# A change to a kernel

A Trainium2 kernel in raw Bass. Each change is traced through the code before it is run; then its result is given, and at the end why.

## The inputs

From the reference program:

~~~python
kernel_name = 'mk_seq_preln_d1_jaxref_r4_1eb070'
_drawn_inputs = setup_inputs
def setup_inputs(seed: int=0):
    np.random.seed(seed)
    _w = jnp.asarray
    def _L0_attn_setup():
        import jax, jax.numpy as jnp
        import numpy as np
        import math
        B, N, E, D = (4, 2048, 256, 64)
        key = jax.random.key(seed)
        kx, kq, kk, kv, ko = jax.random.split(key, 5)
        x = jax.random.normal(kx, (B, N, E), dtype=jnp.float32)
        wq = jnp.sign(jax.random.normal(kq, (D, E), dtype=jnp.float32)) / math.sqrt(E)
        wk = jnp.sign(jax.random.normal(kk, (D, E), dtype=jnp.float32)) / math.sqrt(E)
        wv = jnp.sign(jax.random.normal(kv, (D, E), dtype=jnp.float32)) / math.sqrt(E)
        wo = jnp.sign(jax.random.normal(ko, (E, D), dtype=jnp.float32)) / math.sqrt(D)
        return {'x': x, 'wq': wq, 'wk': wk, 'wv': wv, 'wo': wo}
    _L0_attn_in = _L0_attn_setup()
    def _L0_ffn_setup():
        import jax, jax.numpy as jnp
        import numpy as np
        from jax import lax
        H = 256
        E = 8
        E_MLP = E - 4
        TOP_K = 2
        I = 128
        KC = 4
        SHARED_SCALE = 1.0
        key = jax.random.key(seed)
        ks = jax.random.split(key, 8)
        B, S = (4, 1024)
        s_h = 1.0 / np.sqrt(H)
        s_i = 1.0 / np.sqrt(I)
        return {'hidden_states': jax.random.normal(ks[0], (B, S, H), dtype=jnp.float32), 'Wr': jax.random.normal(ks[1], (H, E), dtype=jnp.float32) * s_h, 'router_bias': jnp.zeros((E,), dtype=jnp.float32), 'Wg': jax.random.normal(ks[2], (E_MLP, H, I), dtype=jnp.float32) * s_h, 'Wu': jax.random.normal(ks[3], (E_MLP, H, I), dtype=jnp.float32) * s_h, 'Wd': jax.random.normal(ks[4], (E_MLP, I, H), dtype=jnp.float32) * s_i, 'conv_w': jax.random.normal(ks[5], (KC, 1, H), dtype=jnp.float32) * (1.0 / np.sqrt(KC)), 'conv_b': jnp.zeros((H,), dtype=jnp.float32)}
    _L0_ffn_in = _L0_ffn_setup()
    _d = {'L0_attn_x': _L0_attn_in['x'], 'L0_attn_wq': _L0_attn_in['wq'], 'L0_attn_wk': _L0_attn_in['wk'], 'L0_attn_wv': _L0_attn_in['wv'], 'L0_attn_wo': _L0_attn_in['wo'], 'L0_ffn_Wr': _L0_ffn_in['Wr'], 'L0_ffn_router_bias': _L0_ffn_in['router_bias'], 'L0_ffn_Wg': _L0_ffn_in['Wg'], 'L0_ffn_Wu': _L0_ffn_in['Wu'], 'L0_ffn_Wd': _L0_ffn_in['Wd'], 'L0_ffn_conv_w': _L0_ffn_in['conv_w'], 'L0_ffn_conv_b': _L0_ffn_in['conv_b']}
    _x0 = _d['L0_attn_x']
    _d['L0_attn_x'] = jax.random.normal(jax.random.fold_in(jax.random.key(seed), 1), (8, 2048, 256), dtype=_x0.dtype)
    del _x0
    return _d
def setup_inputs(seed=0):
    import zlib
    import numpy as np
    out = dict(_drawn_inputs(seed))
    spreads = {'L0_ffn_router_bias': (0.0, 0.8), 'L0_ffn_conv_b': (0.0, 0.8)}
    factors = {'L0_ffn_Wr': 8.0,
     'L0_ffn_Wg': 8.0,
     'L0_ffn_Wu': 8.0,
     'L0_ffn_Wd': 8.0,
     'L0_ffn_conv_w': 8.0}
    for name, (base, spread) in spreads.items():
        noise = np.random.default_rng([zlib.crc32(name.encode()), seed]).standard_normal(out[name].shape)
        drawn = base * np.exp(spread * noise) if base else spread * noise
        out[name] = jnp.asarray(drawn.astype(out[name].dtype))
    for name, factor in factors.items():
        out[name] = (out[name] * factor).astype(out[name].dtype)
    return out
~~~

## The kernel

This version passes the check below. Parts that the changes do not touch are left out, as marked.

~~~python
import math
from contextlib import ExitStack
import concourse.bass as bass
from concourse import mybir
F32 = mybir.dt.float32
F32R = mybir.dt.float32r
U32 = mybir.dt.uint32
ALU = mybir.AluOpType
ACT = mybir.ActivationFunctionType
AXX = mybir.AxisListType.X
P = 128
LAG = {"I": -1, "L": 0, "A": 1, "Q": 2, "X": 4, "B": 5, "R": 6, "C": 7, "Y": 8}
UNROLL = 4
HEAD = 7
EPS_LN = 1e-5
EPS_W = 1e-9
ABSENT = -3.0e38
TAKEN = -2.0e38
class Step:
    def __init__(self, r, s, groups):
        self.r, self.s, self.groups = r, s, groups
    def on(self, stage):
        return 0 <= UNROLL * self.r + self.s - LAG[stage] < self.groups
    def was_on(self, stage):
        return 0 <= UNROLL * self.r + self.s - 1 - LAG[stage] < self.groups
    def later(self, stage, n):
        return UNROLL * self.r + self.s - LAG[stage] >= n
    def first(self, stage):
        return (self.s - LAG[stage]) % UNROLL == 0
    def last(self, stage):
        return (self.s - LAG[stage]) % UNROLL == UNROLL - 1
    def group(self, stage):
        return UNROLL * self.r + (self.s - LAG[stage])
    def slot(self, stage, n):
        return (self.s - LAG[stage]) % n
    def before(self, stage, per=1, extra=0):
        n = UNROLL * self.r + self.s - LAG[stage]
        return per * min(max(n, 0), self.groups) + extra
    def uses(self, stage, n, per=1, extra=0):
        k = (self.s - LAG[stage]) // n
        return self.r * (UNROLL // n * per) + (k * per + extra)
    def chains(self, per=1, extra=0):
        k = (self.s - LAG["B"] - 1) // UNROLL + 1
        return per * min(max(self.r + k, 0), self.groups // UNROLL) + extra
    def chain(self):
        return self.first("B") and self.on("B")
    def drain(self):
        return self.on("C") and not self.on("A") and not self.chain()
def at(stage, group, groups):
    return Step(0, group + LAG[stage], groups)
GU_BANK = [k % 3 for k in range(8)]
def program(nc, x, wq, wkT, wvT, woT, wr, rbias, wg, wu, wd, convwb, cw_rows, out):
    T, H = x.shape
    D = wq.shape[0]
    NE = wr.shape[1]
    EM, _, I = wg.shape
    KC = convwb.shape[1] - 1
    HC = H // P
    TG = 4
    GT = TG * P
    NG = T // GT
    SCALE = math.sqrt(3.0 / D)
    assert D == 64 and I == P and HC == 2 and NG % UNROLL == 0
    ROUNDS = (NG + max(LAG.values())) // UNROLL
# ... lines 65 to 67 left out
    with ctx:
        def sb(name, shape, dt=F32):
            return ctx.enter_context(nc.sbuf_tensor(name, shape, dt))
        def bank(name):
            return ctx.enter_context(nc.psum_tensor(name, [P, 512], F32))
        def sem(name):
            return ctx.enter_context(nc.semaphore(name))
        wq_sb = sb("wq_sb", [D, H])
        wq2 = sb("wq2", [P, HC, 2 * D], F32R)
        wkT_sb = sb("wkT_sb", [P, HC, D])
        wvT_sb = sb("wvT_sb", [P, HC, D])
        woT_sb = sb("woT_sb", [D, H])
        wr_sb = sb("wr_sb", [P, HC, NE])
        wgu_hi = sb("wgu_hi", [P, 2, EM, HC, I], F32R)
        wgu_lo = sb("wgu_lo", [P, 2, EM, HC, I], F32R)
        wd_hi = sb("wd_hi", [P, EM, H], F32R)
        wd_lo = sb("wd_lo", [P, EM, H], F32R)
        conv_w = sb("conv_w", [P, HC, KC + 1])
        bias8 = sb("bias8", [P, NE])
        ident = sb("ident", [P, P])
        one_e = sb("one_e", [P, TG * NE])
        eps_ln = sb("eps_ln", [P, TG])
        zero4 = sb("zero4", [P, TG])
        half_neg = sb("half_neg", [P, TG])
        inv_e = sb("inv_e", [P, TG * NE])
# ... lines 93 to 110 left out
        mv2 = sb("mv2", [P, TG, 2])
        negm2 = sb("negm2", [P, TG])
        rstd2 = sb("rstd2", [P, 2, TG])
        shift2 = sb("shift2", [P, 2, TG])
        x2 = sb("x2", [P, 2, TG, H])
        PAD = KC - 1
        x2T = sb("x2T", [P, 2, HC, PAD + GT])
        x2T_hi = sb("x2T_hi", [P, 2, HC, GT], F32R)
        x2T_lo = sb("x2T_lo", [P, 2, HC, GT], F32R)
        logits = sb("logits", [P, TG * NE])
        enx = sb("enx", [P, TG * NE])
        den = sb("den", [P, TG * NE])
        score = sb("score", [P, TG, NE])
        biased = sb("biased", [P, TG, NE + 6])
        top8 = sb("top8", [P, TG, 8])
        two8 = sb("two8", [P, TG, 8])
        marked = sb("marked", [P, TG, NE + 6])
        raw = sb("raw", [P, TG, NE])
        wsum = sb("wsum", [P, TG])
# ... lines 130 to 152 left out
        ps_sh = [bank(f"ps_sh{k}") for k in range(2)]
# ... lines 154 to 188 left out
        veps2 = sem("veps2")
        rstd2_ready = sem("rstd2_ready")
        shift2_ready = sem("shift2_ready")
        x2_ready = sem("x2_ready")
        x2T_done = sem("x2T_done")
        x2T_ready = sem("x2T_ready")
        x2Thi_ready = sem("x2Thi_ready")
        x2Tlo_ready = sem("x2Tlo_ready")
        halo_ready = sem("halo_ready")
        router_done = sem("router_done")
        logits_ready = sem("logits_ready")
        enx_ready = sem("enx_ready")
        den_ready = sem("den_ready")
        rt = sem("rt")
        cw_ready = sem("cw_ready")
        cwT_done = sem("cwT_done")
        cwT_ready = sem("cwT_ready")
        gu_done = sem("gu_done")
        gate_ready = sem("gate_ready")
        gatew_ready = sem("gatew_ready")
# ... lines 209 to 223 left out
        CT = HC * PAD
        N_CONST = 8
        N_LOADS = 6 + 2 * EM + 1
        RT = 7 + 2 * TG
        NSPLIT = 3
        def steps(body):
            for n in range(HEAD, ROUNDS * UNROLL):
                body(Step(n // UNROLL, n % UNROLL, NG))
# ... lines 232 to 234 left out
            def load_x(st):
                if st.later("I", 4):
                    sp.wait_ge(xn_ready, st.before("I", TG, -3 * TG))
                sp.dma_start(xa[:, st.slot("I", 4)], x_rows[:, bass.ds(st.group("I") * TG, TG), :])\
                    .then_inc(xa_loaded[st.slot("I", 4)], 16)
            def load_acc(st):
                k = st.slot("X", 4)
                if st.later("X", 4):
                    sp.wait_ge(out_stored[k], st.uses("X", 4, 32))
                sp.dma_start(acc[:, k], x_rows[:, bass.ds(st.group("X") * TG, TG), :])\
                    .then_inc(acc_loaded[k], 16)
            def spread_weights(st):
                k = st.slot("R", 2)
                rows = cw_rows[bass.ds(st.group("R"), 1)]
                sp.wait_ge(cwT_ready, st.before("R", 1, 1))
                sp.dma_start(rows.rearrange("a e (t n) -> (a e t) n", t=TG), cwT[:, :]).then_inc(cw_stored, 16)
                sp.wait_ge(cw_stored, st.before("R", 16, 16))
                if st.before("R") < 2:
                    sp.wait_ge(whi_ready, NSPLIT)
                    sp.wait_ge(wlo_ready, NSPLIT)
                for e in range(EM):
                    sp.dma_start(cwb[:, k, e], rows[0, e].partition_broadcast(P)).then_inc(cwb_loaded[k][e], 16)
# ... lines 257 to 295 left out
        def _(pe):
            def three(dst, a_hi, a_lo, b_hi, b_lo, start, stop):
                nc.tensor.matmul(dst, a_hi, b_hi, start=start, stop=False, skip_group_check=True)
                nc.tensor.matmul(dst, a_hi, b_lo, start=False, stop=False, skip_group_check=True)
                return nc.tensor.matmul(dst, a_lo, b_hi, start=False, stop=stop, skip_group_check=True)
            def gate_up(st, k):
                e, w = divmod(k, 2)
                q = st.slot("C", 2)
                if k == 0:
                    pe.wait_ge(x2Tlo_ready, st.before("C", HC, HC))
                if k >= 3:
                    ke, kw = divmod(k - 3, 2)
                    pe.wait_ge((gate_ready, hid_ready)[kw], st.before("C", EM, ke + 1))
                else:
                    ke, kw = divmod((6, 7, 5)[k], 2)
                    if k == 2 and st.was_on("Q"):
                        pe.wait_ge(qlo_ready, st.before("Q"))
                    elif st.later("C", 1):
                        pe.wait_ge((gate_ready, hid_ready)[kw], st.before("C", EM, ke + 1 - EM))
                for c in range(HC):
                    last = three(ps_gu[GU_BANK[k]][:, :], wgu_hi[:, w, e, c], wgu_lo[:, w, e, c],
                                 x2T_hi[:, q, c], x2T_lo[:, q, c], c == 0, c == HC - 1)
                last.then_inc(gu_done, 1)
            def down(st, stage, e):
                pe.wait_ge(hidlo_ready[e % 2], st.before(stage, EM // 2, e // 2 + 1))
                q = e % 2
                for h in range(2):
                    for k in range(2):
                        tok = slice((2 * h + k) * P, (2 * h + k + 1) * P)
                        last = three(ps_y[h][:, k * H:(k + 1) * H], hid_hi[:, q, tok], hid_lo[:, q, tok],
                                     wd_hi[:, e], wd_lo[:, e], False, e == EM - 1)
                    if h == 0 and e == EM - 1:
                        last.then_inc(y_done, 1)
                last.then_inc(down_done, 1)
            def conv_transpose(st):
                pe.wait_ge(conv_ready, st.before("C", CT, CT))
                if st.later("C", 1):
                    pe.wait_ge(out_ready, st.before("C", 2))
                for h in range(2):
                    for k in range(2):
                        t = 2 * h + k
                        for c in range(HC):
                            at = k * H + c * P
                            last = nc.tensor.matmul(ps_y[h][:, at:at + P], conv[:, c, t * P:(t + 1) * P],
                                                    ident[:, :], is_transpose=True, start=(at == 0), stop=False,
                                                    skip_group_check=True)
                last.then_inc(conv_moved, 1)
            def gram_matrix(st):
                pe.wait_ge(xn_ready, st.before("A", TG, TG))
# ... lines 345 to 347 left out
                for t in range(TG):
# ... lines 349 to 352 left out
                    last = nc.tensor.matmul(ps_gram[:, H:H + P], xn[:, q, t, P:H], xn[:, q, t, P:H],
                                            start=False, stop=stop, skip_group_check=True)
                last.then_inc(gram_done, 1)
            def xn_transpose(st, c):
                pe.wait_ge(xn_ready, st.before("A", TG, TG))
                g = st.before("A")
                if g >= HEAD - 2:
                    if c == 1 and st.on("R"):
                        pe.wait_ge(cwT_ready, st.before("R", 1, 1))
                    elif st.on("B"):
                        pe.wait_ge(x1_ready, st.before("B", 2, 2 - c))
                    else:
                        pe.wait_ge(xnTlo_ready, st.before("A", HC, c - 1))
                elif g == 2:
                    if c == 0:
                        pe.wait_ge(logits_ready, 1)
                    else:
                        pe.wait_ge(x2Tlo_ready, HC)
                elif g > 0:
                    pe.wait_ge(xnTlo_ready, st.before("A", HC, c - 1))
                for t in range(TG):
                    last = nc.tensor.transpose(ps_sh[c][:, t * P:(t + 1) * P],
                                               xn[:, st.slot("A", 4), t, c * P:(c + 1) * P], ident[:, :])
                last.then_inc(xnT_done, 1)
            def x2_transpose(st, c):
                if st.before("R") == 0:
                    pe.wait_ge(x1_ready, 4 - c)
                elif st.was_on("A"):
                    pe.wait_ge(xnTlo_ready, st.before("A", HC, c - 1))
                elif c == 0:
                    pe.wait_ge(x1_ready, st.before("B", 2))
                else:
                    pe.wait_ge(cwT_ready, st.before("R"))
                for t in range(TG):
                    if c == 0:
                        pe.wait_ge(x2_ready, st.before("R", TG, t + 1))
                    last = nc.tensor.transpose(ps_sh[c][:, t * P:(t + 1) * P],
                                               x2[:, st.slot("R", 2), t, c * P:(c + 1) * P], ident[:, :])
                last.then_inc(x2T_done, 1)
            def router(st):
                pe.wait_ge(x2T_ready, st.before("R", HC, HC))
                pe.wait_ge(x2Tlo_ready, st.before("R", HC, 1))
                b, q = ps_sh[0], st.slot("R", 2)
                for t in range(TG):
                    for c in range(HC):
                        last = nc.tensor.matmul(b[:, t * NE:(t + 1) * NE],
                                                x2T[:, q, c, PAD + t * P:PAD + (t + 1) * P], wr_sb[:, c],
                                                start=(c == 0), stop=(c == HC - 1))
                last.then_inc(router_done, 1)
            def wq_transpose():
                pe.wait_ge(wq_loaded, 16)
                for c in range(HC):
                    last = nc.tensor.transpose(ps_gu[0][:, c * D:(c + 1) * D], wq_sb[:, c * P:(c + 1) * P],
                                               ident[0:D, 0:D])
                last.then_inc(wqT_done, 1)
            def q_project(st):
                if st.before("Q") == 0:
                    pe.wait_ge(wqlo_out, 1)
# ... lines 411 to 416 left out
                for c in range(HC):
                    nc.tensor.matmul(ps_gu[2][:, :], wq2[:, c], xnT_hi[:, q, c], start=(c == 0), stop=False,
                                     skip_group_check=True)
                    last = nc.tensor.matmul(ps_gu[2][:, :], wq2[:, c], xnT_lo[:, q, c], start=False,
                                            stop=(c == HC - 1), skip_group_check=True)
                last.then_inc(q_done, 1)
            def attention(st, h):
                if h == 0 and st.chain():
                    pe.wait_ge(flo_out, st.chains(1, 1))
                if st.before("B") == 0:
                    pe.wait_ge(xnTlo_ready, 2 * HC - h)
                elif st.before("B") == 1:
                    pe.wait_ge(x1_ready, 1 + h)
                elif h == 0:
                    pe.wait_ge(x2Tlo_ready, st.before("R", HC, HC))
                else:
                    pe.wait_ge(logits_ready, st.before("R", 1, 1))
                if h == 0:
                    pe.wait_ge(qhi_ready, st.before("B", 2, 2))
                    pe.wait_ge(qlo_ready, st.before("B", 1, 1))
                b, q = ps_sh[1 - h], st.slot("B", 4)
                for k in range(2):
                    tok = slice((2 * h + k) * P, (2 * h + k + 1) * P)
                    at = slice(k * H, (k + 1) * H)
                    nc.tensor.matmul(b[:, at], q1[:, q, tok], f1[:, :], start=True, stop=False, skip_group_check=True)
                    last = nc.tensor.matmul(b[:, at], q2[:, q, tok], f2[:, :], start=False, stop=True,
                                            skip_group_check=True)
                last.then_inc(attn_done, 1)
            def weights_transpose(st):
                pe.wait_ge(cw_ready, st.before("R", 1, 1))
                if st.before("R") == 0:
                    pe.wait_ge(xnTlo_ready, 5 * HC)
                elif st.on("B"):
                    pe.wait_ge(x1_ready, st.before("B", 2, 1))
                else:
                    pe.wait_ge(x2Tlo_ready, st.before("R", HC, HC))
                nc.tensor.transpose(ps_sh[1][0:EM * TG, 0:P],
                                    cw[:, st.slot("R", 2), 0:EM].rearrange("p e t -> p (e t)"), ident[:, :])\
                    .then_inc(cwT_done, 1)
            def chain_gramT(st):
                pe.wait_ge(gram_out, st.chains(1, 1))
                nc.tensor.transpose(ps_gram[:, 0:P], gram[:, 1], ident[:, :]).then_inc(gramT_done, 1)
            def chain_p1(st):
                pe.wait_ge(gramT_out, st.chains(1, 1))
                for m, blocks in enumerate((((0, 0), (3, 1)), ((1, 0), (2, 1)))):
                    for n, (b, c) in enumerate(blocks):
                        last = nc.tensor.matmul(ps_gram[:, m * D:(m + 1) * D], gram[:, b], wvT_sb[:, c],
                                                start=(n == 0), stop=(n == len(blocks) - 1))
                last.then_inc(p1_done, 1)
            def chain_et(st):
                pe.wait_ge(p1_out, st.chains(1, 1))
                for c in range(HC):
                    last = nc.tensor.matmul(ps_gram[0:D, 0:D], p1[:, c], wkT_sb[:, c], start=(c == 0),
                                            stop=(c == HC - 1))
                last.then_inc(et_done, 1)
            def chain_f(st):
                nc.tensor.matmul(ps_gram[:, 0:H], et[:, :, :].rearrange("v a k -> v (a k)"), woT_sb[:, :],
                                 start=True, stop=True).then_inc(f_done, 1)
            def head():
                pe.wait_ge(ident_ready, 1)
# ... lines 477 to 492 left out
                q_project(at("Q", 1, NG))
                for n in range(2):
                    attention(at("B", n, NG), 0)
                    attention(at("B", n, NG), 1)
                gram_matrix(at("A", 4, NG))
                r = at("R", 0, NG)
                x2_transpose(r, 0)
                x2_transpose(r, 1)
                router(r)
                xn_transpose(at("A", 2, NG), 0)
                xn_transpose(at("A", 2, NG), 1)
                xn_transpose(at("A", 3, NG), 0)
                xn_transpose(at("A", 3, NG), 1)
                q_project(at("Q", 2, NG))
                gram_matrix(at("A", 5, NG))
                xn_transpose(at("A", 4, NG), 0)
                xn_transpose(at("A", 4, NG), 1)
                q_project(at("Q", 3, NG))
                pe.wait_ge(wlo_ready, NSPLIT)
# ... lines 512 to 518 left out
            def body(st):
# ... lines 520 to 536 left out
                    gate_up(st, 2)
                if m_on:
                    chain_et(st)
                if r_on:
                    router(st)
                if m_on:
                    pe.wait_ge(et_out, st.chains(2, 2))
                if c_on:
                    gate_up(st, 3)
                if m_on:
                    chain_f(st)
                if b_on and drain:
                    attention(st, 0)
                if c_on:
                    gate_up(st, 4)
                if b_on and drain:
                    attention(st, 1)
                if c_on:
                    conv_transpose(st)
# ... lines 556 to 582 left out
        def _(act):
            def copy(dst, src, scale=1.0):
                return nc.scalar.activation(dst, src, ACT.Copy, scale=scale)
            def silu(st, e):
                act.wait_ge(gu_done, st.before("C", 2 * EM, 2 * e + 1))
                if st.later("C", 1) or e > 1:
                    act.wait_ge(hid_ready, st.before("C", EM, e - 1))
                nc.scalar.activation(gate[:, e % 2], ps_gu[GU_BANK[2 * e]][:, :], ACT.Silu)\
                    .then_inc(gate_ready, 1)
            def hid_high(st, e):
                act.wait_ge(hid_ready, st.before("C", EM, e + 1))
                if st.later("C", 1) or e > 1:
                    act.wait_ge(down_done, st.before("C", EM, e - 1))
                copy(hid_hi[:, e % 2], hid[:, e % 2]).then_inc(hidhi_ready, 1)
            def x2T_out(st, c):
                act.wait_ge(x2T_done, st.before("R", HC, c + 1))
                q = st.slot("R", 2)
                if c == 0:
                    if st.later("R", 1):
                        act.wait_ge(halo_ready, st.before("R"))
                    if st.later("R", 2):
                        act.wait_ge(conv_ready, st.before("R", CT, -CT))
                        act.wait_ge(gu_done, st.before("R", 2 * EM, -2 * EM))
                copy(x2T[:, q, c, PAD:PAD + GT], ps_sh[c][:, :]).then_inc(x2T_ready, 1)
                copy(x2T_hi[:, q, c], ps_sh[c][:, :]).then_inc(x2Thi_ready, 1)
            def chain_copy(st, done, count, pairs, out_sem, scale=1.0):
                act.wait_ge(done, count)
                for dst, src in pairs:
                    copy(dst, src, scale).then_inc(out_sem, 1)
            def split_weights():
                act.wait_ge(w_loaded, 16 * N_LOADS)
                copy(wgu_hi[:, 0].rearrange("p e c i -> p (e c i)"), wg_st.rearrange("p e c i -> p (e c i)"))\
                    .then_inc(whi_ready, 1)
                copy(wgu_hi[:, 1].rearrange("p e c i -> p (e c i)"), wu_st.rearrange("p e c i -> p (e c i)"))\
                    .then_inc(whi_ready, 1)
                copy(wd_hi[:, :, :], wd_st).then_inc(whi_ready, 1)
            def wq_high():
                act.wait_ge(wqT_done, 1)
                copy(wq2[:, :, 0:D], ps_gu[0][:, 0:HC * D].rearrange("p (c d) -> p c d", c=HC)).then_inc(wqhi_out, 1)
            def q_high(st):
                act.wait_ge(q_done, st.before("Q", 1, 1))
                k = st.slot("Q", 4)
                if st.later("Q", 4):
                    act.wait_ge(attn_done, st.before("Q", 2, -6))
                copy(q1[:, k], ps_gu[2][:, :]).then_inc(qhi_ready, 1)
                act.wait_ge(qhi_ready, st.before("Q", 2, 1))
                copy(q2[D:P, k], q1[0:D, k].bitcast(F32)).then_inc(qhi_ready, 1)
            def xnT_high(st, c):
                act.wait_ge(xnT_done, st.before("A", HC, c + 1))
                copy(xnT_hi[:, st.slot("A", 2), c], ps_sh[c][:, :]).then_inc(xnThi_ready, 1)
            def norm1(st):
                q, f = st.slot("L", 4), st.slot("L", 2)
                act.wait_ge(shift1_ready, st.before("L", 1, 1))
                if st.later("L", 4):
                    act.wait_ge(gram_done, st.before("L", 1, -3))
                    act.wait_ge(xnT_done, st.before("L", HC, -3 * HC))
                for t in range(TG):
                    nc.scalar.activation(xn[:, q, t], xa[:, q, t], ACT.Identity, bias=shift1[:, f, t:t + 1],
                                         scale=rstd1[:, f, t:t + 1]).then_inc(xn_ready, 1)
            def norm2(st):
                q = st.slot("B", 2)
                act.wait_ge(shift2_ready, st.before("B", 1, 1))
                if st.later("B", 2):
                    act.wait_ge(relu_added[st.slot("B", 2)], st.uses("B", 2, 16))
                    act.wait_ge(x2T_done, st.before("B", HC, -HC))
                for t in range(TG):
                    nc.scalar.activation(x2[:, q, t], acc[:, st.slot("B", 4), t], ACT.Identity,
                                         bias=shift2[:, q, t:t + 1], scale=rstd2[:, q, t:t + 1]).then_inc(x2_ready, 1)
            def gram_copy(st):
                chain_copy(st, gram_done, st.before("A"),
                           [(gram[:, 0:3], ps_gram[:, 0:3 * P].rearrange("p (b n) -> p b n", b=3))], gram_out)
            def gramT_copy(st):
                chain_copy(st, gramT_done, st.chains(1, 1), [(gram[:, 3], ps_gram[:, 0:P])], gramT_out)
            def p1_copy(st):
                chain_copy(st, p1_done, st.chains(1, 1),
                           [(p1[:, :, :], ps_gram[:, 0:HC * D].rearrange("p (c d) -> p c d", c=HC))], p1_out)
            def et_copy(st):
                chain_copy(st, et_done, st.chains(1, 1),
                           [(et[:, 0], ps_gram[0:D, 0:D]), (et[:, 1], ps_gram[0:D, 0:D])], et_out, SCALE)
            def f_copy(st):
                chain_copy(st, f_done, st.chains(1, 1),
                           [(f1[:, :], ps_gram[:, 0:H]), (f2[0:D, :], ps_gram[0:D, 0:H])], fhi_out)
            def logits_copy(st):
                act.wait_ge(router_done, st.before("R", 1, 1))
                if st.later("R", 1):
                    act.wait_ge(enx_ready, st.before("R"))
                copy(logits[:, :], ps_sh[0][:, 0:TG * NE]).then_inc(logits_ready, 1)
            def conv_begin(st):
                q = st.slot("R", 2)
                act.wait_ge(x2T_ready, st.before("R", HC, HC))
                if st.later("R", 1):
                    act.wait_ge(conv_moved, st.before("R"))
                for c in range(HC):
                    nc.scalar.activation(conv[:, c], x2T[:, q, c, PAD:PAD + GT], ACT.Identity,
                                         bias=conv_w[:, c, KC:KC + 1], scale=conv_w[:, c, PAD:PAD + 1])\
                        .then_inc(tap_ready, 1)
            def weights_copy(st):
                act.wait_ge(cwT_done, st.before("R", 1, 1))
                if st.later("R", 1):
                    act.wait_ge(cw_stored, st.before("R", 16))
                copy(cwT[:, :], ps_sh[1][0:EM * TG, 0:P]).then_inc(cwT_ready, 1)
            def head():
                norm1(at("L", 0, NG))
# ... lines 686 to 698 left out
                et_copy(b)
                f_copy(b)
                q_high(at("Q", 1, NG))
                norm1(at("L", 5, NG))
                norm2(at("B", 0, NG))
                x2T_out(r, 0)
                x2T_out(r, 1)
                norm2(at("B", 1, NG))
                logits_copy(r)
                xnT_high(at("A", 2, NG), 0)
                xnT_high(at("A", 2, NG), 1)
                xnT_high(at("A", 3, NG), 0)
                xnT_high(at("A", 3, NG), 1)
                q_high(at("Q", 2, NG))
                norm1(at("L", 6, NG))
                xnT_high(at("A", 4, NG), 0)
                xnT_high(at("A", 4, NG), 1)
                q_high(at("Q", 3, NG))
                conv_begin(r)
# ... lines 718 to 721 left out
            def body(st):
# ... lines 723 to 734 left out
                    p1_copy(st)
                if c_on:
                    silu(st, 1)
                if m_on:
                    et_copy(st)
                if r_on:
                    logits_copy(st)
                if m_on:
                    f_copy(st)
                if c_on:
                    hid_high(st, 0)
                if c_on:
                    silu(st, 2)
                    hid_high(st, 1)
                    q = st.slot("C", 2)
                    act.wait_ge(skip_ready, st.before("C", 2, 2))
                    for t in range(TG):
                        a = acc[:, st.slot("C", 4), t]
                        nc.scalar.activation(a, a, ACT.Identity, bias=skip_bias[:, q, t:t + 1],
# ... lines 754 to 781 left out
        def _(dve):
            v = nc.vector
            def turn(sem, count):
                dve.wait_ge(sem, count)
                v.tensor_copy(tick[:, :], ident[0:1, 0:1])
            def hidden(st, e):
                dve.wait_ge(gatew_ready, st.before("C", EM, e + 1))
                dve.wait_ge(gu_done, st.before("C", 2 * EM, 2 * e + 2))
                if st.later("C", 1) or e > 1:
                    dve.wait_ge(hidlo_ready[e % 2], st.before("C", EM // 2, e // 2))
                v.tensor_tensor(hid[:, e % 2], ps_gu[GU_BANK[2 * e + 1]][:, :], gate[:, e % 2], ALU.mult)\
                    .then_inc(hid_ready, 1)
            def hid_low(st, e):
                dve.wait_ge(hidhi_ready, st.before("C", EM, e + 1))
                k = e % 2
                v.tensor_tensor(hid_lo[:, k], hid[:, k], hid_hi[:, k].bitcast(F32), ALU.subtract)\
                    .then_inc(hidlo_ready[k], 1)
            def conv_tap(st, n):
                q, k = st.slot("C", 2), PAD - 1 - n
                for c in range(HC):
                    if n == 0:
                        dve.wait_ge(tap_ready, st.before("C", HC, c + 1))
                    else:
                        dve.wait_ge(conv_ready, st.before("C", CT, HC * (n - 1) + c + 1))
                    v.scalar_tensor_tensor(conv[:, c], x2T[:, q, c, k:k + GT], conv_w[:, c, k:k + 1],
                                           conv[:, c], ALU.mult, ALU.add).then_inc(conv_ready, 1)
            def norm1_stats(st):
                q, f = st.slot("L", 4), st.slot("L", 2)
                dve.wait_ge(xa_loaded[q], st.uses("L", 4, 16, 16))
                if st.later("L", 2):
                    dve.wait_ge(shift1_ready, st.before("L", 1, -1))
                for t in range(TG):
                    v.bn_stats(stats1[:, f, t], xa[:, q, t]).then_inc(stat1, 1)
                turn(stat1, st.before("L", TG, TG))
                for t in range(TG):
                    v.bn_aggr(mv1[:, f, t], stats1[:, f, t]).then_inc(aggr1, 1)
            def residual(st, h):
                q = st.slot("B", 4)
                dve.wait_ge(attn_done, st.before("B", 2, h + 1))
                if h == 0:
                    dve.wait_ge(acc_loaded[q], st.uses("B", 4, 16, 16))
                two = acc[:, q, 2 * h:2 * h + 2].rearrange("p t n -> p (t n)")
                v.tensor_tensor(two, ps_sh[1 - h][:, :], two, ALU.add).then_inc(x1_ready, 1)
            def norm2_stats(st):
                dve.wait_ge(x1_ready, st.before("B", 2, 2))
                if st.later("B", 1):
                    dve.wait_ge(shift2_ready, st.before("B"))
                for t in range(TG):
                    v.bn_stats(stats2[:, t], acc[:, st.slot("B", 4), t]).then_inc(stat2, 1)
                turn(stat2, st.before("B", TG, TG))
                for t in range(TG):
                    v.bn_aggr(mv2[:, t], stats2[:, t]).then_inc(aggr2, 1)
            def flat(t):
                return t.rearrange("p t e -> p (t e)")
            def route(st):
                q = st.slot("R", 2)
                issued = [0]
                def after():
                    dve.wait_ge(rt, st.before("R", RT, issued[0]))
                def done(ins):
                    issued[0] += 1
                    ins.then_inc(rt, 1)
# ... lines 844 to 870 left out
                v.tensor_tensor(cw[:, q].rearrange("p e t -> p t e"), raw[:, :, :],
                                winv[:, :].unsqueeze(2).broadcast_to([P, TG, NE]), ALU.mult).then_inc(cw_ready, 1)
                assert issued[0] == RT
            def x2T_low(st, c):
                q = st.slot("R", 2)
                dve.wait_ge(x2Thi_ready, st.before("R", HC, c + 1))
                v.tensor_tensor(x2T_lo[:, q, c], ps_sh[c][:, :], x2T_hi[:, q, c].bitcast(F32), ALU.subtract)\
                    .then_inc(x2Tlo_ready, 1)
            def wq_low():
                dve.wait_ge(wqhi_out, 1)
                v.tensor_tensor(wq2[:, :, D:2 * D], ps_gu[0][:, 0:HC * D].rearrange("p (c d) -> p c d", c=HC),
                                wq2[:, :, 0:D].bitcast(F32), ALU.subtract).then_inc(wqlo_out, 1)
            def q_low(st):
                k = st.slot("Q", 4)
                dve.wait_ge(qhi_ready, st.before("Q", 2, 1))
                if st.later("Q", 4):
                    dve.wait_ge(attn_done, st.before("Q", 2, -6))
                v.tensor_tensor(q2[0:D, k], ps_gu[2][0:D, :], q1[0:D, k].bitcast(F32), ALU.subtract)\
                    .then_inc(qlo_ready, 1)
            def split_weights():
                dve.wait_ge(w_loaded, 16 * N_LOADS)
                dve.wait_ge(whi_ready, NSPLIT)
                for hi, lo, full in ((wgu_hi[:, 0].rearrange("p e c i -> p (e c i)"),
                                      wgu_lo[:, 0].rearrange("p e c i -> p (e c i)"),
                                      wg_st.rearrange("p e c i -> p (e c i)")),
                                     (wgu_hi[:, 1].rearrange("p e c i -> p (e c i)"),
                                      wgu_lo[:, 1].rearrange("p e c i -> p (e c i)"),
                                      wu_st.rearrange("p e c i -> p (e c i)")),
                                     (wd_hi[:, :, :], wd_lo[:, :, :], wd_st)):
                    v.tensor_tensor(lo, full, hi.bitcast(F32), ALU.subtract).then_inc(wlo_ready, 1)
            def output(st, h):
                k = st.slot("Y", 4)
                if h == 0:
                    dve.wait_ge(y_done, st.before("Y", 1, 1))
                else:
                    dve.wait_ge(down_done, st.before("Y", EM, EM))
                dve.wait_ge(relu_added[st.slot("Y", 2)], st.uses("Y", 2, 16, 16))
                two = acc[:, k, 2 * h:2 * h + 2].rearrange("p t n -> p (t n)")
                v.tensor_tensor(two, ps_y[h][:, :], two, ALU.add).then_inc(out_ready, 1)
            def halo(st):
                q = st.slot("R", 2)
                if st.later("R", 1):
                    dve.wait_ge(x2T_ready, st.before("R", HC))
                if st.later("R", 2):
                    dve.wait_ge(conv_ready, st.before("R", CT, -CT))
                if st.first("R"):
                    v.memset(x2T[:, q, :, 0:PAD], 0.0).then_inc(halo_ready, 1)
                else:
                    v.tensor_copy(x2T[:, q, :, 0:PAD], x2T[:, 1 - q, :, GT:GT + PAD]).then_inc(halo_ready, 1)
            def f_low(st):
                dve.wait_ge(fhi_out, st.chains(2, 2))
                v.tensor_tensor(f2[D:P, :], ps_gram[D:P, 0:H], f1[D:P, :].bitcast(F32), ALU.subtract)\
                    .then_inc(flo_out, 1)
            def xnT_low(st, c):
                q = st.slot("A", 2)
                dve.wait_ge(xnThi_ready, st.before("A", HC, c + 1))
                v.tensor_tensor(xnT_lo[:, q, c], ps_sh[c][:, :], xnT_hi[:, q, c].bitcast(F32), ALU.subtract)\
                    .then_inc(xnTlo_ready, 1)
            def head():
# ... lines 930 to 932 left out
                for c in range(HC):
                    dve.wait_ge(xnT_done, c + 1)
                    v.tensor_copy(xnT_hi[:, 0, c], ps_sh[c][:, :]).then_inc(xnThi_ready, 1)
                    xnT_low(a, c)
                wq_low()
# ... lines 938 to 1022 left out
        def _(pool):
            g = nc.gpsimd
            g.memset(ident[:, :], 0.0).then_inc(zeroed, 1)
            pool.wait_ge(zeroed, 1)
            g.affine_select(out=ident[:, :], in_=ident[:, :], compare_op=ALU.not_equal, fill=1.0, base=0,
                            pattern=[[-1, P]], channel_multiplier=1).then_inc(ident_ready, 1)
            g.memset(biased[:, :, :], ABSENT).then_inc(const_ready, 1)
            g.memset(two8[:, :, :], ABSENT).then_inc(const_ready, 1)
            g.memset(one_e[:, :], 1.0).then_inc(const_ready, 1)
            g.memset(half_neg[:, :], -0.5).then_inc(const_ready, 1)
            g.memset(inv_e[:, :], math.exp(-1.0)).then_inc(const_ready, 1)
            g.memset(eps_ln[:, :], EPS_LN).then_inc(const_ready, 1)
            g.memset(zero4[:, :], 0.0).then_inc(const_ready, 1)
            g.memset(ones4[:, :], 1.0).then_inc(const_ready, 1)
            pool.wait_ge(const_ready, N_CONST)
            def norm_factors(mv, negm, rstd, shift, aggr, aggr_n, veps, veps_n, rstd_ready, rstd_n, ready):
                pool.wait_ge(aggr, aggr_n)
                g.tensor_tensor(mv[:, :, 1], mv[:, :, 1], eps_ln[:, :], ALU.add).then_inc(veps, 1)
                g.tensor_tensor(negm, zero4[:, :], mv[:, :, 0], ALU.subtract).then_inc(veps, 1)
                pool.wait_ge(veps, veps_n)
                g.tensor_tensor(rstd, mv[:, :, 1], half_neg[:, :], ALU.pow).then_inc(rstd_ready, 1)
                pool.wait_ge(rstd_ready, rstd_n)
                g.tensor_tensor(shift, negm, rstd, ALU.mult).then_inc(ready, 1)
            def norm1_factors(st):
                if st.on("L"):
                    f = st.slot("L", 2)
                    if st.later("L", 2):
                        pool.wait_ge(xn_ready, st.before("L", TG, -TG))
                    norm_factors(mv1[:, f], negm1[:, f], rstd1[:, f], shift1[:, f], aggr1, st.before("L", TG, TG), veps1,
                                 st.before("L", 2, 2), rstd1_ready, st.before("L", 1, 1), shift1_ready)
            def gate_weight(st, e):
                q = st.slot("C", 2)
                pool.wait_ge(cwb_loaded[q][e], st.uses("C", 2, 16, 16))
                pool.wait_ge(gate_ready, st.before("C", EM, e + 1))
                g.tensor_tensor(gate[:, e % 2], gate[:, e % 2], cwb[:, q, e], ALU.mult).then_inc(gatew_ready, 1)
            def last_low(st):
                pool.wait_ge(hidhi_ready, st.before("C", EM, EM))
                g.tensor_tensor(hid_lo[:, 1], hid[:, 1], hid_hi[:, 1].bitcast(F32), ALU.subtract)\
                    .then_inc(hidlo_ready[1], 1)
            def relu_add(st):
                pool.wait_ge(ident_added, st.before("C", TG, TG))
                pool.wait_ge(relu_ready, st.before("C", TG, TG))
                k, q = st.slot("C", 4), st.slot("C", 2)
                g.dma_start(acc[:, k].rearrange("p t n -> p (t n)"), x2[:, q].rearrange("p t n -> p (t n)"),
                            accum_op=ALU.add).then_inc(relu_added[q], 16)
            def norm2_factors(st):
                if st.later("B", 2):
                    pool.wait_ge(x2_ready, st.before("B", TG, -TG))
                q = st.slot("B", 2)
                if st.later("B", 2):
                    pool.wait_ge(skip_ready, st.before("B", 2, -2))
                norm_factors(mv2[:, :, :], negm2[:, :], rstd2[:, q], shift2[:, q], aggr2, st.before("B", TG, TG), veps2,
                             st.before("B", 2, 2), rstd2_ready, st.before("B", 1, 1), shift2_ready)
            def skip_factors(st):
                q = st.slot("R", 2)
                pool.wait_ge(cw_ready, st.before("R", 1, 1))
                if st.later("R", 2):
                    pool.wait_ge(ident_added, st.before("R", TG, -TG))
                g.tensor_tensor(coef[:, :], cw[:, q, EM], cw[:, q, EM + 2], ALU.add).then_inc(coef_ready, 1)
                pool.wait_ge(coef_ready, st.before("R", 1, 1))
                g.tensor_tensor(coef_rstd[:, :], coef[:, :], rstd2[:, q], ALU.mult).then_inc(coefr_ready, 1)
                g.tensor_tensor(skip_bias[:, q], coef[:, :], shift2[:, q], ALU.mult).then_inc(skip_ready, 1)
                pool.wait_ge(coefr_ready, st.before("R", 1, 1))
                g.tensor_tensor(skip_scale[:, q], coef_rstd[:, :], ones4[:, :], ALU.add).then_inc(skip_ready, 1)
            def power(st):
                pool.wait_ge(logits_ready, st.before("R", 1, 1))
                g.tensor_tensor(enx[:, :], inv_e[:, :], logits[:, :], ALU.pow).then_inc(enx_ready, 1)
                pool.wait_ge(enx_ready, st.before("R", 1, 1))
                if st.later("R", 1):
                    pool.wait_ge(rt, st.before("R", RT, 1 - RT))
                g.tensor_tensor(den[:, :], enx[:, :], one_e[:, :], ALU.add).then_inc(den_ready, 1)
            def head():
                for n in range(HEAD):
                    norm1_factors(at("L", n, NG))
                norm2_factors(at("B", 0, NG))
                norm2_factors(at("B", 1, NG))
                power(at("R", 0, NG))
                skip_factors(at("R", 0, NG))
# ... lines 1101 to 1125 left out
def kernel(**inputs):
# ... lines 1127 to 1131 left out
    B, N, H = a["attn_x"].shape
    KC = a["ffn_conv_w"].shape[0]
    EM = a["ffn_Wg"].shape[0]
# ... lines 1135 to 1148 left out
    for name, v in laid_out.items():
        v = np.ascontiguousarray(v)
        arrays[f"in_{name}"] = v
        args.append(nc.dram_tensor(f"in_{name}", v.shape, mybir.dt.from_np(v.dtype), kind="ExternalInput").ap())
    group = 4 * P
    args.append(nc.dram_tensor("cw_rows", (B * N // group, EM, group), F32, kind="Internal").ap())
    args.append(nc.dram_tensor("out_0", (B * N, H), F32, kind="ExternalOutput").ap())
# ... lines 1156 to 1159 left out
~~~

## The check

Each version is built for the chip and then run in the instruction-level simulator with its race detector on. The run must end, and the outputs must be finite and agree with the reference within bounds. A version can fail by a data race, a semaphore race, a deadlock, NaN or inf, wrong values, a read of memory that it has not written, or a refusal by the build. The simulator fills memory that was never written with NaN and refuses most reads of bytes that still belong to an earlier tile. The race detector takes semaphore waits and drains, with what follows from them, as order. Queue order serves between TensorE's matmuls and transposes, except in the row-tile case below; on another engine it does not order a compute instruction's write after an earlier compute instruction's read, whatever the distance. It also counts as data races, when nothing orders them, two engines on one PSUM bank and 32-partition quadrant, reads included; two matmuls from different row tiles of one tiling mode into one bank and quadrant; and two Pool instructions in which different Q7 cores both read or both write the same 16 partitions, the cores being counted from each operand's start partition. A wait on an engine's compute instruction covers its earlier compute instructions. Most reads of SBUF or PSUM bytes last written under another tensor's name are refused, padding included.

## Change 1, to the kernel above

~~~diff
--- before.py
+++ after.py
@@ -78,6 +78,7 @@
         wvT_sb = sb("wvT_sb", [P, HC, D])
         woT_sb = sb("woT_sb", [D, H])
         wr_sb = sb("wr_sb", [P, HC, NE])
+        wr2 = sb("wr2", [P, HC, P], F32R)
         wgu_hi = sb("wgu_hi", [P, 2, EM, HC, I], F32R)
         wgu_lo = sb("wgu_lo", [P, 2, EM, HC, I], F32R)
         wd_hi = sb("wd_hi", [P, EM, H], F32R)
@@ -117,7 +118,9 @@
         x2T = sb("x2T", [P, 2, HC, PAD + GT])
         x2T_hi = sb("x2T_hi", [P, 2, HC, GT], F32R)
         x2T_lo = sb("x2T_lo", [P, 2, HC, GT], F32R)
-        logits = sb("logits", [P, TG * NE])
+        logitsT = sb("logitsT", [2 * NE, GT])
+        parts = sb("parts", [P, TG, 2 * NE])
+        logits = sb("logits", [P, TG, NE])
         enx = sb("enx", [P, TG * NE])
         den = sb("den", [P, TG * NE])
         score = sb("score", [P, TG, NE])
@@ -195,7 +198,11 @@
         x2Thi_ready = sem("x2Thi_ready")
         x2Tlo_ready = sem("x2Tlo_ready")
         halo_ready = sem("halo_ready")
+        wr_zeroed, wrhi_out, wrlo_out = sem("wr_zeroed"), sem("wrhi_out"), sem("wrlo_out")
         router_done = sem("router_done")
+        logitsT_ready = sem("logitsT_ready")
+        parts_done = sem("parts_done")
+        parts_ready = sem("parts_ready")
         logits_ready = sem("logits_ready")
         enx_ready = sem("enx_ready")
         den_ready = sem("den_ready")
@@ -365,7 +372,7 @@
                         pe.wait_ge(xnTlo_ready, st.before("A", HC, c - 1))
                 elif g == 2:
                     if c == 0:
-                        pe.wait_ge(logits_ready, 1)
+                        pe.wait_ge(parts_ready, 1)
                     else:
                         pe.wait_ge(x2Tlo_ready, HC)
                 elif g > 0:
@@ -390,15 +397,26 @@
                                                x2[:, st.slot("R", 2), t, c * P:(c + 1) * P], ident[:, :])
                 last.then_inc(x2T_done, 1)
             def router(st):
-                pe.wait_ge(x2T_ready, st.before("R", HC, HC))
+                if st.before("R") == 0:
+                    pe.wait_ge(wrlo_out, 1)
+                b, q = ps_sh[0], st.slot("R", 2)
                 pe.wait_ge(x2Tlo_ready, st.before("R", HC, 1))
-                b, q = ps_sh[0], st.slot("R", 2)
+                for c in range(HC):
+                    if c == 1:
+                        pe.wait_ge(x2Thi_ready, st.before("R", HC, HC))
+                    nc.tensor.matmul(b[:, :], wr2[:, c], x2T_hi[:, q, c], start=(c == 0), stop=False,
+                                     skip_group_check=True)
+                    if c == 1:
+                        pe.wait_ge(x2Tlo_ready, st.before("R", HC, HC))
+                    last = nc.tensor.matmul(b[:, :], wr2[:, c], x2T_lo[:, q, c], start=False, stop=(c == HC - 1),
+                                            skip_group_check=True)
+                last.then_inc(router_done, 1)
+            def logits_transpose(st):
+                pe.wait_ge(logitsT_ready, st.before("R", 1, 1))
                 for t in range(TG):
-                    for c in range(HC):
-                        last = nc.tensor.matmul(b[:, t * NE:(t + 1) * NE],
-                                                x2T[:, q, c, PAD + t * P:PAD + (t + 1) * P], wr_sb[:, c],
-                                                start=(c == 0), stop=(c == HC - 1))
-                last.then_inc(router_done, 1)
+                    last = nc.tensor.transpose(ps_sh[0][:, t * 2 * NE:(t + 1) * 2 * NE],
+                                               logitsT[0:2 * NE, t * P:(t + 1) * P], ident[0:2 * NE, 0:2 * NE])
+                last.then_inc(parts_done, 1)
             def wq_transpose():
                 pe.wait_ge(wq_loaded, 16)
                 for c in range(HC):
@@ -430,7 +448,7 @@
                 elif h == 0:
                     pe.wait_ge(x2Tlo_ready, st.before("R", HC, HC))
                 else:
-                    pe.wait_ge(logits_ready, st.before("R", 1, 1))
+                    pe.wait_ge(parts_ready, st.before("R", 1, 1))
                 if h == 0:
                     pe.wait_ge(qhi_ready, st.before("B", 2, 2))
                     pe.wait_ge(qlo_ready, st.before("B", 1, 1))
@@ -499,6 +517,7 @@
                 x2_transpose(r, 0)
                 x2_transpose(r, 1)
                 router(r)
+                logits_transpose(r)
                 xn_transpose(at("A", 2, NG), 0)
                 xn_transpose(at("A", 2, NG), 1)
                 xn_transpose(at("A", 3, NG), 0)
@@ -543,6 +562,8 @@
                     pe.wait_ge(et_out, st.chains(2, 2))
                 if c_on:
                     gate_up(st, 3)
+                if r_on:
+                    logits_transpose(st)
                 if m_on:
                     chain_f(st)
                 if b_on and drain:
@@ -664,9 +685,13 @@
                            [(f1[:, :], ps_gram[:, 0:H]), (f2[0:D, :], ps_gram[0:D, 0:H])], fhi_out)
             def logits_copy(st):
                 act.wait_ge(router_done, st.before("R", 1, 1))
+                copy(logitsT[0:2 * NE, :], ps_sh[0][0:2 * NE, :]).then_inc(logitsT_ready, 1)
+            def parts_copy(st):
+                act.wait_ge(parts_done, st.before("R", 1, 1))
                 if st.later("R", 1):
-                    act.wait_ge(enx_ready, st.before("R"))
-                copy(logits[:, :], ps_sh[0][:, 0:TG * NE]).then_inc(logits_ready, 1)
+                    act.wait_ge(logits_ready, st.before("R"))
+                copy(parts[:, :, :], ps_sh[0][:, 0:TG * 2 * NE].rearrange("p (t n) -> p t n", t=TG))\
+                    .then_inc(parts_ready, 1)
             def conv_begin(st):
                 q = st.slot("R", 2)
                 act.wait_ge(x2T_ready, st.before("R", HC, HC))
@@ -705,6 +730,7 @@
                 x2T_out(r, 1)
                 norm2(at("B", 1, NG))
                 logits_copy(r)
+                parts_copy(r)
                 xnT_high(at("A", 2, NG), 0)
                 xnT_high(at("A", 2, NG), 1)
                 xnT_high(at("A", 3, NG), 0)
@@ -741,6 +767,8 @@
                     logits_copy(st)
                 if m_on:
                     f_copy(st)
+                if r_on:
+                    parts_copy(st)
                 if c_on:
                     hid_high(st, 0)
                 if c_on:
@@ -889,6 +917,9 @@
                     .then_inc(qlo_ready, 1)
             def split_weights():
                 dve.wait_ge(w_loaded, 16 * N_LOADS)
+                dve.wait_ge(wrhi_out, 1)
+                v.tensor_tensor(wr2[:, :, NE:2 * NE], wr_sb[:, :, :], wr2[:, :, 0:NE].bitcast(F32), ALU.subtract)\
+                    .then_inc(wrlo_out, 1)
                 dve.wait_ge(whi_ready, NSPLIT)
                 for hi, lo, full in ((wgu_hi[:, 0].rearrange("p e c i -> p (e c i)"),
                                       wgu_lo[:, 0].rearrange("p e c i -> p (e c i)"),
@@ -1029,6 +1060,7 @@
             g.memset(biased[:, :, :], ABSENT).then_inc(const_ready, 1)
             g.memset(two8[:, :, :], ABSENT).then_inc(const_ready, 1)
             g.memset(one_e[:, :], 1.0).then_inc(const_ready, 1)
+            g.memset(wr2[:, :, :].bitcast(F32), 0.0).then_inc(wr_zeroed, 1)
             g.memset(half_neg[:, :], -0.5).then_inc(const_ready, 1)
             g.memset(inv_e[:, :], math.exp(-1.0)).then_inc(const_ready, 1)
             g.memset(eps_ln[:, :], EPS_LN).then_inc(const_ready, 1)
@@ -1085,8 +1117,14 @@
                 pool.wait_ge(coefr_ready, st.before("R", 1, 1))
                 g.tensor_tensor(skip_scale[:, q], coef_rstd[:, :], ones4[:, :], ALU.add).then_inc(skip_ready, 1)
             def power(st):
+                pool.wait_ge(parts_ready, st.before("R", 1, 1))
+                if st.later("R", 1):
+                    pool.wait_ge(enx_ready, st.before("R"))
+                g.tensor_tensor(logits[:, :, :], parts[:, :, 0:NE], parts[:, :, NE:2 * NE], ALU.add)\
+                    .then_inc(logits_ready, 1)
                 pool.wait_ge(logits_ready, st.before("R", 1, 1))
-                g.tensor_tensor(enx[:, :], inv_e[:, :], logits[:, :], ALU.pow).then_inc(enx_ready, 1)
+                g.tensor_tensor(enx[:, :], inv_e[:, :], logits[:, :, :].rearrange("p t e -> p (t e)"), ALU.pow)\
+                    .then_inc(enx_ready, 1)
                 pool.wait_ge(enx_ready, st.before("R", 1, 1))
                 if st.later("R", 1):
                     pool.wait_ge(rt, st.before("R", RT, 1 - RT))
~~~

### Trace

1. The hunks, in order.
- SBUF: new `wr2` [128, 2, 128] F32R, 1 KiB per partition.
- SBUF: new `logitsT` [16, 512] (2 KiB) and `parts` [128, 4, 16] (256 B); `logits` becomes 3-D with the same bytes.
- Semaphores: `wr_zeroed`, `wrhi_out`, `wrlo_out`, `logitsT_ready`, `parts_done`, `parts_ready`.
- PE `xn_transpose`: at g == 2, c == 0 the wait moves from `logits_ready` to `parts_ready`.
- PE `router`: four F32R matmuls over the whole of `ps_sh[0]`; new `logits_transpose` into columns 0 to 63 of the same bank.
- PE `attention`, h == 1: waits on `parts_ready`.
- PE head and body: calls of `logits_transpose`.
- ACT: `logits_copy` now fills `logitsT`; new `parts_copy`, called in head and body.
- DVE `split_weights`: waits on `wrhi_out`, writes `wr2[:, :, NE:2 * NE]`, increments `wrlo_out`.
- Pool: memset of `wr2`, incrementing `wr_zeroed`.
- Pool `power`: adds the two halves of `parts` into `logits`, then the power.

2. Shapes and operands. NE = 8, so columns 0:8 of `wr2` are meant for the high weights, 8:16 for the low, and the rest for zeros. The stationary operand is [128, 128], the moving one [128, 512], the output one 2 KiB bank. `logits_transpose` takes [16, 128] against `ident[0:16, 0:16]` and gives [128, 16] at columns 16t; the last block ends at 64. The ACT copy reads PSUM partitions 0:16. Pool reads `parts` and `logits`, both SBUF, so the rule in the Trainium skill's PSUM page that GpSimd cannot touch PSUM is kept. Growth is about 3.25 KiB; the full total cannot be formed because declarations are left out.

3. PSUM order on `ps_sh[0]`. Does the new `router` overwrite the transpose while it is still read? For group 0 it waits on `x2Tlo_ready` >= 1. That increment is from `x2T_low(r, 0)`, which reads `ps_sh[0]` and itself waits on `x2Thi_ready` >= 1, after both ACT copies of c = 0. Both readers are done. The c = 1 operands have `x2Thi_ready` >= 2 and `x2Tlo_ready` >= 2. For a middle group 5 the counts are 11, 12 and 12. The dropped `x2T_ready` wait is not needed, since `router` no longer reads `x2T`.

4. Second half of the chain. For group 0, `router_done` = 1 lets ACT write `logitsT` and raise `logitsT_ready` to 1. PE then overwrites the bank after that read, raises `parts_done` to 1, and ACT copies to `parts`, raising `parts_ready` to 1. For group n the next `logitsT` write waits on `router_done` n + 1. PE's group n - 1 transpose precedes that router in queue order, and the PSUM page says matmuls complete in program order, so the old `logitsT` has been read. `parts` is rewritten after `logits_ready` >= n, Pool's previous add. `logits` is rewritten after `enx_ready` >= n. The later users of `ps_sh[0]` wait on `parts_ready`, or on something after it where the printed lines show it. These places close.

5. Body order. PE issues `router`, `gate_up(st, 3)`, `logits_transpose`, `chain_f`; ACT issues `logits_copy`, `f_copy`, `parts_copy`. Does ACT's `f_copy` need something behind `parts_copy`? It needs `f_done`, which PE issues after `logits_transpose`, which needs `logitsT_ready` from the earlier `logits_copy`. No cycle appears there. `gate_up(st, 3)` waits on `gate_ready` of expert 0, whose silu call lies in left-out lines.

6. Writers of `wr2`. Zeros: `g.memset(wr2[:, :, :].bitcast(F32), 0.0).then_inc(wr_zeroed, 1)`. Low part: the DVE subtract into columns 8:16, which reads `wr2[:, :, 0:NE]`. High part: which instruction writes columns 0:8? ACT's printed `split_weights` has copies to `wgu_hi` twice and to `wd_hi`, each incrementing `whi_ready`, and the diff has no hunk there. No line of the diff copies `wr_sb` into `wr2[:, :, 0:NE]`.

7. Could such a line sit in a left-out part? `wr2` and `wrhi_out` are both declared by this diff, so a use would have to be an added line, and every added line is in a hunk. The hunk offsets confirm it: the hunk at old 543 starts at new 562 (+19) and adds 2; the next, old 664, starts at new 685 (+21). Nothing was added between, where ACT's `split_weights` lies. The remaining offsets, 25, 26, 28, 31 and 32, also match the additions of the hunks before them. So the high copy does not exist.

8. Counting the semaphores. `wr_zeroed` is incremented once and waited on by nobody. `wrhi_out` is waited on by `dve.wait_ge(wrhi_out, 1)` and incremented by nothing; it stays at 0. `wrlo_out` is incremented only by the subtract behind that wait.

9. Following it through. DVE, on reaching `split_weights`, stops at `wrhi_out` >= 1 for ever. The call is in a left-out head, but either case ends alike: PE's head calls `router(r)` for group 0, and there `pe.wait_ge(wrlo_out, 1)` needs that subtract. PE stops before any router matmul, so `router_done` stays 0, ACT stops in `logits_copy(r)` and Pool in `power` at `parts_ready` >= 1. `wlo_ready` also stays below NSPLIT, which PE's head and SP's `spread_weights` need.

10. Could another failure come earlier? The Pool memset of `wr2` meets no other access, because the subtract and the router are never issued. Zeros are initialised data, so no NaN or unwritten read arises. Wrong values would follow from a missing high part, but the run never gets to an output. The memset through an F32 view of an F32R tensor is a write of the same bytes; the Trainium skill does not say whether a builder objects.

11. Weighing. The certain fault is the wait on `wrhi_out`, with zero increments against a needed 1, on every schedule. The missing write of the high router columns is the same omission and lies behind it. The forecast is a hang during the head, with DVE at `wrhi_out` and PE at `wrlo_out`.

Verdict before the run: it deadlocks (chance of passing: 2 in 100).

### Result

The version deadlocked.

~~~text
DeadlockException: Deadlock detected!
simulate(): machine quiescent with 16 timeline(s) still parked — deadlock:
  Core 0: DVE is stuck at I-9259 (TensorTensor, kernel.py:921): wrhi_out (Sem168) is 0 and must be >= 1. Nothing found on this core adds t
~~~

## Trying a fix

Steps 6 to 8 found this fault: the DVE TensorTensor at kernel.py:921 is parked with `wrhi_out` at 0 against 1. The message is cut there. The repair has to supply the missing ACT copy into `wr2[:, :, 0:NE]`, ordered after `wr_zeroed`, with that increment.

~~~diff
--- before.py
+++ after.py
@@ -633,4 +633,6 @@
             def split_weights():
                 act.wait_ge(w_loaded, 16 * N_LOADS)
+                act.wait_ge(wr_zeroed, 1)
+                copy(wr2[:, :, 0:NE], wr_sb[:, :, :]).then_inc(wrhi_out, 1)
                 copy(wgu_hi[:, 0].rearrange("p e c i -> p (e c i)"), wg_st.rearrange("p e c i -> p (e c i)"))\
                     .then_inc(whi_ready, 1)
~~~

`wrhi_out` reaches 1 and `wrlo_out` follows. The Pool zeros precede the high copy, which precedes the low subtract and the router. ACT's call likely comes before `logits_copy(r)`, since DVE reached its own `split_weights` without the router. Risks remain: `w_loaded` only likely covers `wr_sb`, the F32 memset of an F32R tensor could be refused, and left-out readers of `logits` now meet three dimensions. The printed counts close, so a pass is expected. Chance of passing: 87 in 100.

The patched version passed the check.

The run confirms that the patched version builds, ends and agrees with the reference; it was not run on a chip. The patch cures the fault: it supplies both the increment and the missing high weights, and gives up no part of the change. The place of ACT's `split_weights` call and the reach of `w_loaded` over `wr_sb` were guesses at left-out lines, marked likely. That DVE reached its own `split_weights` said nothing about ACT's order. The pass does: behind `logits_copy(r)`, ACT's call would have waited for the router, the router for `wrlo_out`, and DVE's subtract for ACT's copy. The pass also agrees with the guess about `w_loaded`, whose loads are not printed.

## Why change 1 failed

The rule that decides the case, that a wait needs enough increments, comes from the code and the message. Before the change, `router` read `wr_sb` directly, so no split of the router weights and no semaphore for one stood before it.

The Trainium skill's page on debugging hangs lists unsatisfiable semaphore waits as a cause of kernel hangs, so a chip would hang too (not run).

The trace in hindsight. The forecast of a deadlock with DVE at `wrhi_out` was right. Steps 6 to 8 decided it, and they hold. The places that steps 9 and 11 gave for the other engines are not confirmed: the printed part of the message names only DVE, and the order of DVE's head is left out. If DVE stopped before work that the others need, they could have stopped earlier than step 9 says. Step 7's offsets recount: 562 - 543 = 19 and 685 - 664 = 21, with two lines added between, so the diff adds no hidden ACT line there.

Steps 5 and 9 touched left-out calls; step 9 said either case ends alike, and the message shows that DVE did reach the wait. The doubt in step 10 about the memset through an F32 view is settled for this check: the patched version was built and simulated with that memset in it, and it passed.

To carry over. When a change adds a semaphore with a wait on it, find the instruction that increments it, and for an operand split into high and low parts find the writer of each part.
